# A change to a kernel

A Trainium2 kernel in raw Bass for eight cores. Each change is traced through the code before it is run; then its result is given, and at the end why.

## The inputs

From the reference program:

~~~python
kernel_name = 'mk_xattn_ffn_d1_seqx_r8_41d876'
~~~

The reference program's inputs, by name, type and shape, before any split over the cores:

~~~text
x: float32 [4, 256, 256]
ctx_1024: float32 [4, 256, 128]
L0_xattn_in_proj_w: float32 [256, 128]
L0_xattn_conv_w: float32 [256, 4]
L0_xattn_conv_b: float32 [256]
L0_xattn_x_proj_w: float32 [40, 256]
L0_xattn_dt_proj_w: float32 [256, 8]
L0_xattn_dt_proj_b: float32 [256]
L0_xattn_A_log: float32 [256, 16]
L0_xattn_D: float32 [256]
L0_ffn_wg: float32 [8, 256]
L0_ffn_gate_w: float32 [8, 256, 512]
L0_ffn_up_w: float32 [8, 256, 512]
L0_ffn_down_w: float32 [8, 512, 256]
L0_ffn_shared_gate_w: float32 [256, 512]
L0_ffn_shared_up_w: float32 [256, 512]
L0_ffn_shared_down_w: float32 [512, 256]
~~~

## The kernel

This version passes the check below. Parts that the changes do not touch are left out, as marked.

~~~python
from contextlib import ExitStack
import concourse.bass as bass
from concourse import mybir
F32 = mybir.dt.float32
F32R = mybir.dt.float32r
BF16 = mybir.dt.bfloat16
ALU = mybir.AluOpType
ACT = mybir.ActivationFunctionType
AX_X = mybir.AxisListType.X
P = 128
CORES = 8
B = 4
L = 256
OWN = 128
WIN = 2 * OWN
DM = 128
H = 256
KH = H // P
NS = 16
DR = 8
DC = 4
I = 512
IC = I // P
E = 8
EPS = 1e-5
BC = 2 * NS
R_HIGH, R_DT, R_MID, R_LOW = range(0, P, 2 * NS)
SHARED = E
NG = 4
GROUPS = NS // NG
UNITS = [(k, g) for k in range(KH) for g in range(GROUPS)]
BLOCKS = WIN // P
KINDS = 3
GATE, UP, DOWN = range(KINDS)
TAP_ORDER = [(0, 1), (0, 2), (1, 1), (0, 3), (1, 2), (1, 3)]
MAT = KH * I
EXPERTS = [SHARED] + list(range(E))
STEPS = len(EXPERTS)
RAW = 8
SPLIT = 11
BEFORE = 9
ROUND_AHEAD = 1
SPLIT_AHEAD = 1
assert IC * H == MAT and WIN == L and BLOCKS == 2
def use_order():
    order = []
    for i in range(STEPS + 2):
        if i < STEPS:
            order += [(i, GATE), (i, UP)]
        if i >= 2:
            order.append((i - 2, DOWN))
    return order
ORDER = use_order()
MATS = len(ORDER)
PLACE = {m: n for n, m in enumerate(ORDER)}
ON_VECTOR = {15, 19, 23}
C_CTX = 0
C_INW = C_CTX + DC - 1 + WIN
C_TAPS = C_INW + H
C_CONVB = C_TAPS + KH * DC
C_FIRST = C_CONVB + KH
C_XPW = C_FIRST
C_IDENT = C_XPW + KH * (P + NS)
C_SEL = C_IDENT + P
C_LIVE = C_SEL + NS
C_ALOG = C_LIVE + 1
C_D = C_ALOG + KH * NS
C_RANK = C_D + KH
C_WG = C_RANK + E
C_END = C_WG + KH * E
def build(nc, xz, xo, params, dt_w, weights, out):
    with ExitStack() as stack:
        def sb(name, shape, dt=F32):
            return stack.enter_context(nc.sbuf_tensor(name, shape, dt))
        def sem(name):
            return stack.enter_context(nc.semaphore(name))
        par = sb("par", [P, C_END])
        dtw = sb("dtw", [DR + 1, H])
        xz_sb = sb("xz_sb", [P, KH, H])
        xo_sb = sb("xo_sb", [P, H])
# ... lines 81 to 88 left out
        ident = par[:, C_IDENT:C_SEL]
# ... lines 90 to 101 left out
        conv = sb("conv", [P, KH, WIN])
        tanh_u = sb("tanh_u", [P, KH, WIN])
        u2 = sb("u2", [P, KH, WIN])
# ... lines 105 to 113 left out
        du_t = sb("du_t", [P, KH, BLOCKS, P])
        decay = [sb(f"decay{i}", [P, NG, WIN]) for i in range(2)]
        state = [sb(f"state{i}", [P, NG, WIN]) for i in range(2)]
        part = [sb(f"part{i}", [P, NG, OWN]) for i in range(2)]
        stats = sb("stats", [P, 2 * KH, 6])
        mv = sb("mv", [P, KH + 1, 2])
        neg_half_v = sb("neg_half_v", [P, KH + 1])
        lnv = sb("lnv", [P, KH + 1])
        rstd = sb("rstd", [P, KH + 1])
        nr = sb("nr", [P, KH + 1])
        root = sb("root", [P, KH + 1])
        half_root = sb("half_root", [P, KH])
        shift = sb("shift", [P, KH])
        neg_mean = sb("neg_mean", [P, KH])
        z = sb("z", [P, KH, OWN])
        gate2 = sb("gate2", [P, KH, OWN])
        gate_t = sb("gate_t", [P, H])
        xo_sum = sb("xo_sum", [P, 1])
# ... lines 132 to 143 left out
        both = sb("both", [P, E])
        wts = sb("wts", [P, E + 1])
        def flat(buf, i):
            return buf[:, :, :].rearrange("p n t -> p (n t)")[:, i * I:(i + 1) * I]
# ... lines 148 to 153 left out
        ps_drive = [stack.enter_context(nc.psum_tensor(f"drives{i}", [P, 2 * I], F32)) for i in range(2)]
        bank = [ps_drive[i // 2][:, i % 2 * I:(i % 2 + 1) * I] for i in range(4)]
        bank += [stack.enter_context(nc.psum_tensor(f"bank{i}", [P, I], F32))[:, :] for i in range(4, 8)]
        ps_conv = bank[0:2]
        ps_xdbl = bank[0]
        ps_ut = bank[1].rearrange("p (k b c) -> p k b c", k=KH, b=BLOCKS)
        ps_tanh_z = bank[2][:, 0:H].rearrange("p (k t) -> p k t", k=KH)
        ps_filler = bank[3]
        ps_step = [bank[4 + k][:, 0:BLOCKS * P].rearrange("p (b c) -> p b c", b=BLOCKS) for k in range(KH)]
        ps_c = bank[4]
        ps_gt = bank[5][:, H:]
        ps_y = [bank[5], bank[6]]
        ps_bt = bank[7][:, 0:BLOCKS * NS]
        ps_delta = bank[6:8]
        ps_filler_late = bank[1]
        ps_xct = bank[2:4]
        ps_logits = bank[3][:, 0:E]
        ps_shifted = bank[3][:, 32:32 + E]
# ... lines 172 to 179 left out
        xz_in, xo_in = sem("xz_in"), sem("xo_in")
        w_in = [sem(f"w_in{i}") for i in range(RAW)]
        out_stored = sem("out_stored")
        filler_set, eps_set, ones_set, zeros_set = sem("filler_set"), sem("eps_set"), sem("ones_set"), sem("zeros_set")
# ... lines 184 to 187 left out
        taps_done = [sem(f"taps_done{k}") for k in range(KH)]
        tanh_u_done, u_done = sem("tanh_u_done"), sem("u_done")
        xdbl_done, bt_done, ut_done = sem("xdbl_done"), sem("bt_done"), sem("ut_done")
        dt_rows_done, rows_hi_done, row_rest_done, rows_done = sem("dt_rows_done"), sem("rows_hi_done"), sem("row_rest_done"), sem("rows_done")
        b_t_done, diag_b_done = sem("b_t_done"), sem("diag_b_done")
        dtp_done, abs_done, exp_done, step_w_done, ln_done = sem("dtp_done"), sem("abs_done"), sem("exp_done"), sem("step_w_done"), sem("ln_done")
        q_done, t_done, delta_done, du_done, turned_done = sem("q_done"), sem("t_done"), sem("delta_done"), sem("du_done"), sem("turned_done")
        decay_done, drive_done, scan_done, c_done = sem("decay_done"), sem("drive_done"), sem("scan_done"), sem("c_done")
        part_done, y_done = sem("part_done"), sem("y_done")
        zstats_link, zmv_done, zn_link, z_done = sem("zstats_link"), sem("zmv_done"), sem("zn_link"), sem("z_done")
        vneg_done, shift_done, tanh_z_done, gate2_done = sem("vneg_done"), sem("shift_done"), sem("tanh_z_done"), sem("gate2_done")
        root_done, lnv_done, rstd_done = sem("root_done"), sem("lnv_done"), sem("rstd_done")
        gt_done, gate_t_done = sem("gt_done"), sem("gate_t_done")
        xo_sum_done, gated_y_done, sum0_done, mean_done = sem("xo_sum_done"), sem("gated_y_done"), sem("sum0_done"), sem("mean_done")
# ... lines 202 to 211 left out
        def lo_ready(n):
            if n in ON_VECTOR:
                return lo_vector, sum(m in ON_VECTOR for m in range(n + 1))
            return lo_pool, sum(m not in ON_VECTOR for m in range(n + 1))
        block = stack.enter_context(nc.Block())
        @block.sync
        def _(sp):
            sp.dma_start(par[:, 0:C_FIRST], params[:, 0:C_FIRST]).then_inc(par_in, 16)
            sp.dma_start(par[:, C_FIRST:], params[:, C_FIRST:]).then_inc(par2_in, 16)
            sp.dma_start(dtw[:, :], dt_w).then_inc(dtw_in, 16)
            sp.dma_start(xo_sb[:, :], xo).then_inc(xo_in, 16)
            for n, (i, m) in enumerate(ORDER):
                if n >= RAW:
                    sp.wait_ge(*lo_ready(n - RAW))
                sp.dma_start(w_raw[n % RAW][:, :], weights[EXPERTS[i], m]).then_inc(w_in[n % RAW], 16)
            sp.wait_ge(result_done, 1)
            sp.dma_start(out, result[:, :]).then_inc(out_stored, 16)
            sp.wait_ge(out_stored, 16)
        @block.tensor
        def _(pe):
            def keep_warm(count, bank_of=ps_filler, cols=I):
                for _ in range(count):
                    nc.tensor.matmul(bank_of[:, 0:cols], filler[:, 0:P], filler[:, 0:cols], start=True, stop=True)
# ... lines 235 to 242 left out
                keep_warm(2, cols=3 * P)
            def turn_u(k):
                for b in range(BLOCKS):
                    mm = nc.tensor.transpose(ps_ut[:, k, b, :], u2[:, k, b * P:(b + 1) * P], ident)
                mm.then_inc(ut_done, 1)
            pe.wait_ge(par2_in, 16)
            for k in range(KH):
                pe.wait_ge(u_done, k + 1)
                mm = nc.tensor.matmul(ps_xdbl[:, 0:WIN], xp_w[:, k, 0:P], u2[:, k, :], start=(k == 0), stop=(k == KH - 1))
                if k == 0:
                    turn_u(0)
            mm.then_inc(xdbl_done, 1)
            for b in range(BLOCKS):
                for k in range(KH):
                    mm = nc.tensor.matmul(ps_bt[:, b * NS:(b + 1) * NS], u2[:, k, b * P:(b + 1) * P], xp_w[:, k, P:P + NS],
                                          start=(b == 0 and k == 0), stop=(k == KH - 1), skip_group_check=True)
            mm.then_inc(bt_done, 1)
            pe.wait_ge(dt_rows_done, 1)
            pe.wait_ge(dtw_in, 16)
            for k in range(KH):
                for b in range(BLOCKS):
                    mm = nc.tensor.matmul(ps_step[k][:, b, :], dt_rows[:, b * P:(b + 1) * P], dtw[:, k * P:(k + 1) * P],
                                          start=(b == 0), stop=True, skip_group_check=True)
                mm.then_inc(dtp_done, 1)
            turn_u(1)
            def turn_delta(k):
                pe.wait_ge(delta_done, k + 1)
                for b in range(BLOCKS):
                    mm = nc.tensor.transpose(ps_delta[k][:, b * P:(b + 1) * P], delta_t[:, k, b, :], ident)
                mm.then_inc(turned_done, 1)
            def drives(u):
                k, g = UNITS[u]
                pe.wait_ge(diag_b_done, g + 1)
                pe.wait_ge(du_done, k + 1)
                if u >= 2:
                    pe.wait_ge(scan_done, u - 1)
                some = NG // 2
                for half in range(2):
                    to = ps_drive[1 - u % 2][:, half * I:(half + 1) * I].rearrange("p (n b t) -> p n b t", n=some, b=BLOCKS)
                    first = g * NG + half * some
                    for b in range(BLOCKS):
                        mm = nc.tensor.matmul(to[:, :, b, :], du_t[:, k, b, :], diag_b[:, b, first:first + some, :],
                                              start=(b == 0), stop=True, skip_group_check=True)
                mm.then_inc(drive_done, 1)
            def spread_c(u):
                k, g = UNITS[u]
                if u >= 1:
                    pe.wait_ge(part_done, u)
                for n in range(NG):
                    c = g * NG + n
                    mm = nc.tensor.matmul(ps_c[:, n * OWN:(n + 1) * OWN], sel[:, c:c + 1].to_broadcast([P, P]),
                                          rows[:, :], start=(n == 0), stop=True, skip_group_check=True)
                mm.then_inc(c_done, 1)
            def skip(k):
                nc.tensor.matmul(ps_y[k][:, 0:P], u2[:, k, OWN:], diag_d[:, k, :], start=True, stop=False,
                                 skip_group_check=True)
            def add_states(u):
                k, g = UNITS[u]
                pe.wait_ge(part_done, u + 1)
                for n in range(NG):
                    mm = nc.tensor.matmul(ps_y[k][:, 0:P], part[u % 2][:, n, :], ident, start=False,
                                          stop=(g == GROUPS - 1 and n == NG - 1), is_transpose=True, skip_group_check=True)
                mm.then_inc(y_done, 1)
            turn_delta(0)
            pe.wait_ge(rows_done, 1)
            pe.wait_ge(sel_done, 1)
            spread_c(0)
            pe.wait_ge(gate2_done, 1)
            drives(0)
            pe.wait_ge(b_t_done, 1)
            turn_delta(1)
            for k in range(KH):
                mm = nc.tensor.transpose(ps_gt[:, k * P:(k + 1) * P], gate2[:, k, :], ident)
            mm.then_inc(gt_done, 1)
            pe.wait_ge(du_done, KH)
            drives(1)
            pe.wait_ge(diag_d_done, 1)
            pe.wait_ge(gate_t_done, 1)
            skip(0)
            for u in range(len(UNITS)):
                if u + 2 < len(UNITS):
                    drives(u + 2)
                if u == GROUPS:
                    pe.wait_ge(decay_done, GROUPS)
                    skip(1)
                add_states(u)
                if u + 1 < len(UNITS):
                    spread_c(u + 1)
            pe.wait_ge(gated_y_done, KH)
            keep_warm(3, ps_filler_late)
            for k in range(KH):
                pe.wait_ge(xc_done, k + 1)
                nc.tensor.transpose(ps_xct[k][:, 0:P], xc[:, k * P:(k + 1) * P], ident).then_inc(xct_done, 1)
            def logits():
                pe.wait_ge(xc_t_done, KH)
                for k in range(KH):
                    mm = nc.tensor.matmul(ps_logits, xc_t[:, k, :], wg[:, k, :], start=(k == 0), stop=(k == KH - 1))
                mm.then_inc(logits_done, 1)
            def project(i, m):
                n = PLACE[i, m]
# ... lines 343 to 359 left out
            def turn(i):
                pe.wait_ge(hid_done, i + 1)
                if i >= 2:
                    pe.wait_ge(hid_lo_done, i - 1)
                else:
                    pe.wait_ge(xc_t_done, KH)
                for c in range(IC):
                    mm = nc.tensor.transpose(ps_hid[i % 2][:, c * P:(c + 1) * P], hid[i % 2][:, c * P:(c + 1) * P], ident)
                mm.then_inc(hidt_done, 1)
            def down(i):
                n = PLACE[i, DOWN]
                s = n % SPLIT
                pe.wait_ge(w_hi_done, n + 1)
                pe.wait_ge(hid_hi_done, i + 1)
                low_terms = [(hid_hi, w_lo), (hid_lo, w_hi)]
                todo = [(hid_hi, w_hi)] + (low_terms if i else low_terms[::-1])
                for a, (h, w) in enumerate(todo):
                    if w is w_lo:
                        pe.wait_ge(*lo_ready(n))
                    if h is hid_lo:
                        pe.wait_ge(hid_lo_done, i + 1)
                    for c in range(IC):
                        mm = nc.tensor.matmul(ps_out, h[i % 2][:, c, :], w[s][:, c * H:(c + 1) * H],
                                              start=(i == 0 and a == 0 and c == 0),
                                              stop=(i == STEPS - 1 and a == len(todo) - 1 and c == IC - 1),
                                              skip_group_check=True)
                mm.then_inc(mat_used, 1)
# ... lines 387 to 395 left out
                    down(i - 2)
        @block.scalar
        def _(act):
            act.dma_start(xz_sb[:, :, :], xz.rearrange("(k p) h -> p k h", p=P)).then_inc(xz_in, 16)
            def split_hi(n):
                act.wait_ge(w_in[n % RAW], 16 * (n // RAW + 1))
                if n >= SPLIT:
                    act.wait_ge(mat_used, n - SPLIT + 1)
                nc.scalar.copy(w_hi[n % SPLIT][:, :], w_raw[n % RAW][:, :]).then_inc(w_hi_done, 1)
            def variance_log(at):
                nc.scalar.activation(lnv[:, at], mv[:, at, 1], ACT.Ln, bias=eps[:, :]).then_inc(lnv_done, 1)
            def inverse_root(at, count):
                act.wait_ge(lnv_done, count)
                nc.scalar.activation(rstd[:, at], lnv[:, at], ACT.Exp, scale=-0.5).then_inc(rstd_done, 1)
            def tables(name):
                act.preload_act_table_set(name)
            tables("natural_log_exp_and_others")
            act.wait_ge(par_in, 16)
            for k in range(KH):
                act.wait_ge(xin_done, k + 1)
                nc.scalar.activation(conv[:, k, :], ps_conv[k][:, 0:WIN], ACT.Identity, bias=conv_b[:, k:k + 1],
                                     scale=taps[:, k, 0:1]).then_inc(tap0_done, 1)
            act.wait_ge(eps_set, 1)
            act.wait_ge(zmv_done, 1)
            variance_log(slice(0, KH))
            act.wait_ge(par2_in, 16)
            nc.scalar.activation(a_neg[:, :], a_log, ACT.Exp).then_inc(a_exp_done, 1)
            inverse_root(slice(0, KH), 1)
            tables("exp_and_others")
            for k in range(KH):
                act.wait_ge(taps_done[k], DC - 1)
                nc.scalar.activation(tanh_u[:, k, :], conv[:, k, :], ACT.Tanh, scale=0.5).then_inc(tanh_u_done, 1)
            act.wait_ge(shift_done, 1)
            act.wait_ge(xz_in, 16)
            for k in range(KH):
                nc.scalar.activation(ps_tanh_z[:, k, :], xz_sb[:, k, 0:OWN], ACT.Tanh, bias=shift[:, k:k + 1],
                                     scale=half_root[:, k:k + 1]).then_inc(tanh_z_done, 1)
            tables("natural_log_exp_and_others")
            act.wait_ge(dt_rows_done, 1)
            nc.scalar.mul(rows[:, :], ps_xdbl[:, OWN:WIN], 0.5).then_inc(rows_hi_done, 1)
            act.wait_ge(bt_done, 1)
            act.wait_ge(live_done, 1)
            nc.scalar.mul(b_t[:, 0, :], ps_bt[:, 0:NS], live_half[:, :])
            nc.scalar.mul(b_t[:, 1, :], ps_bt[:, NS:], 0.5).then_inc(b_t_done, 1)
            def step_size(k):
                act.wait_ge(dtp_done, k + 1)
                nc.scalar.activation(step_abs[:, k, :, :], ps_step[k], ACT.Abs).then_inc(abs_done, 1)
            def step_exp(k):
                act.wait_ge(abs_done, k + 1)
                nc.scalar.activation(step_e[:, k, :, :], step_abs[:, k, :, :], ACT.Exp, scale=-1.0).then_inc(exp_done, 1)
            def step_1e(k):
                act.wait_ge(exp_done, k + 1)
                nc.scalar.activation(step_w[:, k, :, :], step_e[:, k, :, :], ACT.Identity, bias=1.0).then_inc(step_w_done, 1)
            def step_log(k):
                act.wait_ge(exp_done, k + 1)
                nc.scalar.activation(step_ln[:, k, :, :], step_e[:, k, :, :], ACT.Ln, bias=1.0).then_inc(ln_done, 1)
            step_size(0)
            step_exp(0)
# ... lines 454 to 456 left out
            step_exp(1)
            step_1e(1)
            step_log(1)
            def decays(u):
                k, g = UNITS[u]
                if u >= 2:
                    act.wait_ge(scan_done, u - 1)
                for n in range(NG):
                    c = k * NS + g * NG + n
                    ins = nc.scalar.activation(decay[u % 2][:, n, 1:], ps_delta[k][:, 1:WIN], ACT.Exp, scale=a_neg[:, c:c + 1])
                ins.then_inc(decay_done, 1)
            act.wait_ge(zeros_set, 1)
            act.wait_ge(a_neg_done, 1)
            split = 0
            for u, (k, g) in enumerate(UNITS):
                act.wait_ge(turned_done, k + 1)
                decays(u)
                if u == 0:
                    act.wait_ge(gt_done, 1)
                    nc.scalar.mul(gate_t[:, :], ps_gt, 0.5).then_inc(gate_t_done, 1)
                else:
                    split_hi(split)
                    split += 1
            while split < BEFORE:
                split_hi(split)
                split += 1
# ... lines 483 to 511 left out
        def _(pool):
            nc.gpsimd.memset(filler[:, :], 1.0).then_inc(filler_set, 1)
            nc.gpsimd.memset(eps[:, :], EPS).then_inc(eps_set, 1)
            nc.gpsimd.memset(dt_rows[:, :], 1.0).then_inc(ones_set, 1)
            nc.gpsimd.memset(decay[0][:, :, 0:1], 0.0)
            nc.gpsimd.memset(decay[1][:, :, 0:1], 0.0).then_inc(zeros_set, 1)
            pool.wait_ge(par2_in, 16)
            nc.gpsimd.tensor_copy(sel[:, :], par[:, C_SEL:C_LIVE]).then_inc(sel_done, 1)
            nc.gpsimd.tensor_scalar(live_half[:, :], live, 0.5, None, ALU.mult).then_inc(live_done, 1)
            pool.wait_ge(a_exp_done, 1)
            nc.gpsimd.tensor_scalar(a_neg[:, :], a_neg[:, :], -1.0, None, ALU.mult).then_inc(a_neg_done, 1)
            y, v, c, r = rstd[:, 0:KH], neg_half_v[:, 0:KH], nr[:, 0:KH], root[:, 0:KH]
            pool.wait_ge(vneg_done, 1)
            pool.wait_ge(rstd_done, 1)
            nc.gpsimd.tensor_tensor(c, y, v, ALU.mult).then_inc(zn_link, 1)
            pool.wait_ge(zn_link, 1)
            nc.gpsimd.tensor_tensor(c, c, y, ALU.mult).then_inc(zn_link, 1)
            pool.wait_ge(zn_link, 2)
            nc.gpsimd.tensor_scalar(c, c, 1.5, None, ALU.add).then_inc(zn_link, 1)
            pool.wait_ge(zn_link, 3)
            nc.gpsimd.tensor_tensor(r, c, y, ALU.mult).then_inc(root_done, 1)
            pool.wait_ge(root_done, 1)
            nc.gpsimd.tensor_scalar(half_root[:, :], r, 0.5, None, ALU.mult).then_inc(zn_link, 1)
            pool.wait_ge(zn_link, 4)
            nc.gpsimd.tensor_tensor(shift[:, :], neg_mean[:, :], half_root[:, :], ALU.mult).then_inc(shift_done, 1)
            def b_diagonals(g):
                for b in range(BLOCKS):
                    ins = nc.gpsimd.tensor_tensor(diag_b[:, b, g * NG:(g + 1) * NG, :],
                                                  ident.unsqueeze(1).to_broadcast([P, NG, P]),
                                                  b_t[:, b, g * NG:(g + 1) * NG].unsqueeze(2).to_broadcast([P, NG, P]), ALU.mult)
                ins.then_inc(diag_b_done, 1)
            def split_lo(n):
                pool.wait_ge(w_hi_done, n + 1)
                nc.gpsimd.tensor_tensor(w_lo[n % SPLIT][:, :], w_raw[n % RAW][:, :], w_hi[n % SPLIT][:, :].bitcast(F32),
                                        ALU.subtract).then_inc(lo_pool, 1)
            nc.gpsimd.tensor_scalar(d_half[:, :], d_skip, 0.5, None, ALU.mult).then_inc(d_half_done, 1)
            pool.wait_ge(b_t_done, 1)
            b_diagonals(0)
            b_diagonals(1)
            pool.wait_ge(d_half_done, 1)
            nc.gpsimd.tensor_tensor(diag_d[:, :, :], ident.unsqueeze(1).to_broadcast([P, KH, P]),
                                    d_half[:, :].unsqueeze(2).to_broadcast([P, KH, P]), ALU.mult).then_inc(diag_d_done, 1)
            b_diagonals(2)
            b_diagonals(3)
            for n in range(MATS):
                if n not in ON_VECTOR:
                    split_lo(n)
        @block.vector
        def _(dve):
            links = {}
            def link(ins, chain):
                links[chain.name] = links.get(chain.name, 0) + 1
                ins.then_inc(chain, 1)
                dve.wait_ge(chain, links[chain.name])
            def split_lo(n):
                dve.wait_ge(w_hi_done, n + 1)
                nc.vector.tensor_tensor(w_lo[n % SPLIT][:, :], w_raw[n % RAW][:, :], w_hi[n % SPLIT][:, :].bitcast(F32),
                                        ALU.subtract).then_inc(lo_vector, 1)
            dve.wait_ge(xz_in, 16)
            for k in range(KH):
                ins = nc.vector.bn_stats(stats[:, k, :], xz_sb[:, k, :])
            link(ins, zstats_link)
            for k in range(KH):
                ins = nc.vector.bn_aggr(mv[:, k, :], stats[:, k, :])
            ins.then_inc(zmv_done, 1)
            def norm_terms():
                dve.wait_ge(zmv_done, 1)
                nc.vector.tensor_scalar(neg_mean[:, :], mv[:, 0:KH, 0], -1.0, None, ALU.mult)
                nc.vector.tensor_scalar(neg_half_v[:, 0:KH], mv[:, 0:KH, 1], EPS, -0.5, ALU.add, ALU.mult).then_inc(vneg_done, 1)
            for k, j in TAP_ORDER:
                if j == 1:
                    dve.wait_ge(tap0_done, k + 1)
                else:
                    dve.wait_ge(taps_done[k], j - 1)
                nc.vector.scalar_tensor_tensor(out=conv[:, k, :], in0=ps_conv[k][:, j:j + WIN],
                                               scalar=taps[:, k, j:j + 1], in1=conv[:, k, :], op0=ALU.mult,
                                               op1=ALU.add).then_inc(taps_done[k], 1)
                if (k, j) == TAP_ORDER[0]:
                    norm_terms()
            for k in range(KH):
                dve.wait_ge(tanh_u_done, k + 1)
                nc.vector.scalar_tensor_tensor(out=u2[:, k, :], in0=tanh_u[:, k, :], scalar=1.0, in1=conv[:, k, :],
                                               op0=ALU.add, op1=ALU.mult).then_inc(u_done, 1)
            dve.wait_ge(root_done, 1)
            for k in range(KH):
                ins = nc.vector.tensor_scalar(z[:, k, :], xz_sb[:, k, 0:OWN], mv[:, k, 0:1], root[:, k:k + 1],
                                              ALU.subtract, ALU.mult)
            ins.then_inc(z_done, 1)
            dve.wait_ge(ones_set, 1)
            dve.wait_ge(xdbl_done, 1)
            nc.vector.tensor_scalar(dt_rows[0:DR, :], ps_xdbl[R_DT:R_DT + DR, 0:WIN], 0.5, None, ALU.mult).then_inc(dt_rows_done, 1)
            dve.wait_ge(z_done, 1)
            dve.wait_ge(tanh_z_done, KH)
            nc.vector.scalar_tensor_tensor(out=gate2[:, :, :], in0=ps_tanh_z, scalar=1.0, in1=z[:, :, :],
                                           op0=ALU.add, op1=ALU.mult).then_inc(gate2_done, 1)
            low = slice(R_MID, P)
            rest_of = ps_xdbl[:, OWN:WIN]
            dve.wait_ge(rows_hi_done, 1)
            link(nc.vector.scalar_tensor_tensor(out=rest_of[low, :], in0=rest_of[low, :], scalar=0.5, in1=rows[low, :],
                                                op0=ALU.mult, op1=ALU.subtract), row_rest_done)
            link(nc.vector.tensor_copy(rows[low, :], rest_of[low, :]), row_rest_done)
            nc.vector.tensor_tensor(rows[R_LOW:, :], rest_of[R_LOW:, :], rows[R_LOW:, :], ALU.subtract).then_inc(rows_done, 1)
            def step_sum(k):
                dve.wait_ge(exp_done, k + 1)
                nc.vector.scalar_tensor_tensor(out=ps_step[k], in0=ps_step[k], scalar=0.0,
                                               in1=step_e[:, k, :, :], op0=ALU.max, op1=ALU.add).then_inc(q_done, 1)
            def step_rest(k):
                dve.wait_ge(step_w_done, k + 1)
                dve.wait_ge(q_done, k + 1)
                nc.vector.scalar_tensor_tensor(out=ps_step[k], in0=step_w[:, k, :, :], scalar=-1.0,
                                               in1=ps_step[k], op0=ALU.add, op1=ALU.subtract).then_inc(t_done, 1)
            def step_total(k):
                dve.wait_ge(ln_done, k + 1)
                dve.wait_ge(t_done, k + 1)
                nc.vector.tensor_tensor(delta_t[:, k, :, :], step_ln[:, k, :, :], ps_step[k],
                                        ALU.subtract).then_inc(delta_done, 1)
            def step_u(k):
                dve.wait_ge(ut_done, KH)
                dve.wait_ge(delta_done, k + 1)
                nc.vector.scalar_tensor_tensor(out=du_t[:, k, :, :], in0=ps_ut[:, k, :, :], scalar=0.5,
                                               in1=delta_t[:, k, :, :], op0=ALU.mult, op1=ALU.mult).then_inc(du_done, 1)
            def scan(u):
                dve.wait_ge(drive_done, u + 1)
                dve.wait_ge(decay_done, u + 1)
                nc.vector.tensor_tensor_scan(state[u % 2][:, :, :].rearrange("p n t -> p (n t)"),
                                             decay[u % 2][:, :, :].rearrange("p n t -> p (n t)"), ps_drive[1 - u % 2][:, :], 0.0,
                                             ALU.mult, ALU.add).then_inc(scan_done, 1)
            def parts(u):
                dve.wait_ge(c_done, u + 1)
                dve.wait_ge(scan_done, u + 1)
                if u >= 2:
                    dve.wait_ge(y_done, u - 1)
                nc.vector.tensor_tensor(part[u % 2][:, :, :], state[u % 2][:, :, OWN:],
                                        ps_c.rearrange("p (n t) -> p n t", n=NG), ALU.mult).then_inc(part_done, 1)
            def gated_y(k):
                at = slice(k * P, (k + 1) * P)
                dve.wait_ge(y_done, (k + 1) * GROUPS)
                nc.vector.scalar_tensor_tensor(out=ps_y[k][:, 0:P], in0=ps_y[k][:, 0:P], scalar=1.0, in1=gate_t[:, at],
                                               op0=ALU.mult, op1=ALU.mult, accum_out=y_sum[:, k:k + 1]).then_inc(gated_y_done, 1)
            step_sum(0)
            step_rest(0)
            step_total(0)
            step_u(0)
            step_sum(1)
            step_rest(1)
            step_total(1)
            step_u(1)
            dve.wait_ge(xo_in, 16)
            nc.vector.tensor_reduce(xo_sum[:, :], xo_sb[:, :], AX_X, ALU.add).then_inc(xo_sum_done, 1)
            dve.wait_ge(zeros_set, 1)
            for u in range(len(UNITS)):
                scan(u)
                if u == GROUPS + 1:
                    dve.wait_ge(gate_t_done, 1)
                    gated_y(0)
                parts(u)
                if u == GROUPS + 1:
                    dve.wait_ge(gated_y_done, 1)
                    dve.wait_ge(xo_sum_done, 1)
                    nc.vector.tensor_scalar(sum0[:, :], y_sum[:, 0:1], xo_sum[:, :], None, ALU.add).then_inc(sum0_done, 1)
            gated_y(1)
            dve.wait_ge(gated_y_done, KH)
            dve.wait_ge(sum0_done, 1)
            nc.vector.tensor_scalar(mean[:, :], y_sum[:, 1:2], sum0[:, :], 1.0 / H, ALU.add, ALU.mult).then_inc(mean_done, 1)
            dve.wait_ge(mean_done, 1)
            for k in range(KH):
# ... lines 678 to 706 left out
            def route(ins):
                link(ins, route_link)
# ... lines 709 to 765 left out
def kernel(x, ctx_1024, L0_xattn_in_proj_w, L0_xattn_conv_w, L0_xattn_conv_b, L0_xattn_x_proj_w,
# ... lines 767 to 771 left out
    def halves(a):
        a = np.asarray(a).reshape(-1, P, int(np.prod(np.shape(a)[1:], dtype=int)))
        return a.transpose(1, 0, 2).reshape(P, -1)
# ... lines 775 to 789 left out
    for core in range(CORES):
        batch, half = divmod(core, 2)
# ... lines 792 to 796 left out
        params = np.concatenate([
# ... lines 798 to 800 left out
            np.tile(np.arange(E, 0, -1, dtype=np.float32), (P, 1)), halves(np.asarray(L0_ffn_wg).T)], axis=1)
# ... lines 802 to 809 left out
    args = [nc.dram_tensor(name, a.shape, mybir.dt.from_np(a.dtype), kind="ExternalInput").ap()
            for name, a in in_maps[0].items()]
    args.append(nc.dram_tensor("out", (OWN, H), F32, kind="ExternalOutput").ap())
# ... lines 813 to 816 left out
~~~

## The check

Each version is built for the chip and then run in the instruction-level simulator with its race detector on. The run must end, and the outputs must be finite and agree with the reference within bounds. A version can fail by a data race, a semaphore race, a deadlock, NaN or inf, wrong values, a read of memory that it has not written, or a refusal by the build. The simulator fills memory that was never written with NaN and refuses most reads of bytes that still belong to an earlier tile. The race detector takes semaphore waits and drains, with what follows from them, as order. Queue order serves between TensorE's matmuls and transposes, except in the row-tile case below; on another engine it does not order a compute instruction's write after an earlier compute instruction's read, whatever the distance. It also counts as data races, when nothing orders them, two engines on one PSUM bank and 32-partition quadrant, reads included; two matmuls from different row tiles of one tiling mode into one bank and quadrant; and two Pool instructions in which different Q7 cores both read or both write the same 16 partitions, the cores being counted from each operand's start partition. A wait on an engine's compute instruction covers its earlier compute instructions. Most reads of SBUF or PSUM bytes last written under another tensor's name are refused, padding included.

## Change 1, to the kernel above

~~~diff
--- before.py
+++ after.py
@@ -38,9 +38,9 @@
 STEPS = len(EXPERTS)
 RAW = 8
 SPLIT = 11
-BEFORE = 9
-ROUND_AHEAD = 1
-SPLIT_AHEAD = 1
+BEFORE = 11
+ROUND_AHEAD = 0
+SPLIT_AHEAD = 0
 assert IC * H == MAT and WIN == L and BLOCKS == 2
 def use_order():
     order = []
@@ -156,16 +156,16 @@
         bank += [stack.enter_context(nc.psum_tensor(f"bank{i}", [P, I], F32))[:, :] for i in range(4, 8)]
         ps_conv = bank[0:2]
         ps_xdbl = bank[0]
-        ps_ut = bank[1].rearrange("p (k b c) -> p k b c", k=KH, b=BLOCKS)
-        ps_tanh_z = bank[2][:, 0:H].rearrange("p (k t) -> p k t", k=KH)
+        ps_ut = [bank[at][:, from_col:from_col + BLOCKS * P].rearrange("p (b c) -> p b c", b=BLOCKS)
+                 for at, from_col in ((1, 0), (7, H))]
+        ps_gt = bank[7][:, H:]
+        ps_tanh_z = ps_gt.rearrange("p (k t) -> p k t", k=KH)
         ps_filler = bank[3]
-        ps_step = [bank[4 + k][:, 0:BLOCKS * P].rearrange("p (b c) -> p b c", b=BLOCKS) for k in range(KH)]
+        ps_step = [bank[at][:, 0:BLOCKS * P].rearrange("p (b c) -> p b c", b=BLOCKS) for at in (4, 7)]
         ps_c = bank[4]
-        ps_gt = bank[5][:, H:]
         ps_y = [bank[5], bank[6]]
-        ps_bt = bank[7][:, 0:BLOCKS * NS]
+        ps_bt = bank[6][:, H:H + BLOCKS * NS]
         ps_delta = bank[6:8]
-        ps_filler_late = bank[1]
         ps_xct = bank[2:4]
         ps_logits = bank[3][:, 0:E]
         ps_shifted = bank[3][:, 32:32 + E]
@@ -192,6 +192,7 @@
         b_t_done, diag_b_done = sem("b_t_done"), sem("diag_b_done")
         dtp_done, abs_done, exp_done, step_w_done, ln_done = sem("dtp_done"), sem("abs_done"), sem("exp_done"), sem("step_w_done"), sem("ln_done")
         q_done, t_done, delta_done, du_done, turned_done = sem("q_done"), sem("t_done"), sem("delta_done"), sem("du_done"), sem("turned_done")
+        half_decay_done, half_drive_done = sem("half_decay_done"), sem("half_drive_done")
         decay_done, drive_done, scan_done, c_done = sem("decay_done"), sem("drive_done"), sem("scan_done"), sem("c_done")
         part_done, y_done = sem("part_done"), sem("y_done")
         zstats_link, zmv_done, zn_link, z_done = sem("zstats_link"), sem("zmv_done"), sem("zn_link"), sem("z_done")
@@ -219,6 +220,7 @@
             sp.dma_start(par[:, 0:C_FIRST], params[:, 0:C_FIRST]).then_inc(par_in, 16)
             sp.dma_start(par[:, C_FIRST:], params[:, C_FIRST:]).then_inc(par2_in, 16)
             sp.dma_start(dtw[:, :], dt_w).then_inc(dtw_in, 16)
+            sp.dma_start(xz_sb[:, :, :], xz.rearrange("(k p) h -> p k h", p=P)).then_inc(xz_in, 16)
             sp.dma_start(xo_sb[:, :], xo).then_inc(xo_in, 16)
             for n, (i, m) in enumerate(ORDER):
                 if n >= RAW:
@@ -243,7 +245,7 @@
                 keep_warm(2, cols=3 * P)
             def turn_u(k):
                 for b in range(BLOCKS):
-                    mm = nc.tensor.transpose(ps_ut[:, k, b, :], u2[:, k, b * P:(b + 1) * P], ident)
+                    mm = nc.tensor.transpose(ps_ut[k][:, b, :], u2[:, k, b * P:(b + 1) * P], ident)
                 mm.then_inc(ut_done, 1)
             pe.wait_ge(par2_in, 16)
             for k in range(KH):
@@ -260,13 +262,19 @@
             pe.wait_ge(dt_rows_done, 1)
             pe.wait_ge(dtw_in, 16)
             for k in range(KH):
+                if k == 1:
+                    turn_u(1)
                 for b in range(BLOCKS):
                     mm = nc.tensor.matmul(ps_step[k][:, b, :], dt_rows[:, b * P:(b + 1) * P], dtw[:, k * P:(k + 1) * P],
                                           start=(b == 0), stop=True, skip_group_check=True)
                 mm.then_inc(dtp_done, 1)
-            turn_u(1)
+            keep_warm(3)
+            for step in (exp_done, q_done, t_done):
+                pe.wait_ge(step, 1)
+                keep_warm(2)
             def turn_delta(k):
                 pe.wait_ge(delta_done, k + 1)
+                pe.wait_ge(b_t_done, 1)
                 for b in range(BLOCKS):
                     mm = nc.tensor.transpose(ps_delta[k][:, b * P:(b + 1) * P], delta_t[:, k, b, :], ident)
                 mm.then_inc(turned_done, 1)
@@ -283,6 +291,8 @@
                     for b in range(BLOCKS):
                         mm = nc.tensor.matmul(to[:, :, b, :], du_t[:, k, b, :], diag_b[:, b, first:first + some, :],
                                               start=(b == 0), stop=True, skip_group_check=True)
+                    if u == 0 and half == 0:
+                        mm.then_inc(half_drive_done, 1)
                 mm.then_inc(drive_done, 1)
             def spread_c(u):
                 k, g = UNITS[u]
@@ -304,32 +314,37 @@
                                           stop=(g == GROUPS - 1 and n == NG - 1), is_transpose=True, skip_group_check=True)
                 mm.then_inc(y_done, 1)
             turn_delta(0)
+            drives(0)
             pe.wait_ge(rows_done, 1)
             pe.wait_ge(sel_done, 1)
             spread_c(0)
-            pe.wait_ge(gate2_done, 1)
-            drives(0)
-            pe.wait_ge(b_t_done, 1)
+            drives(1)
+            pe.wait_ge(du_done, KH)
             turn_delta(1)
-            for k in range(KH):
-                mm = nc.tensor.transpose(ps_gt[:, k * P:(k + 1) * P], gate2[:, k, :], ident)
-            mm.then_inc(gt_done, 1)
-            pe.wait_ge(du_done, KH)
-            drives(1)
             pe.wait_ge(diag_d_done, 1)
-            pe.wait_ge(gate_t_done, 1)
             skip(0)
             for u in range(len(UNITS)):
                 if u + 2 < len(UNITS):
                     drives(u + 2)
+                if u == 1:
+                    pe.wait_ge(gate2_done, 1)
+                    for k in range(KH):
+                        mm = nc.tensor.transpose(ps_gt[:, k * P:(k + 1) * P], gate2[:, k, :], ident)
+                    mm.then_inc(gt_done, 1)
                 if u == GROUPS:
                     pe.wait_ge(decay_done, GROUPS)
                     skip(1)
                 add_states(u)
                 if u + 1 < len(UNITS):
                     spread_c(u + 1)
+                if u == len(UNITS) - 2:
+                    pe.wait_ge(scan_done, len(UNITS) - 1)
+                    keep_warm(5)
+                    pe.wait_ge(scan_done, len(UNITS))
+                    keep_warm(3)
+            keep_warm(1)
             pe.wait_ge(gated_y_done, KH)
-            keep_warm(3, ps_filler_late)
+            keep_warm(2)
             for k in range(KH):
                 pe.wait_ge(xc_done, k + 1)
                 nc.tensor.transpose(ps_xct[k][:, 0:P], xc[:, k * P:(k + 1) * P], ident).then_inc(xct_done, 1)
@@ -396,7 +411,6 @@
                     down(i - 2)
         @block.scalar
         def _(act):
-            act.dma_start(xz_sb[:, :, :], xz.rearrange("(k p) h -> p k h", p=P)).then_inc(xz_in, 16)
             def split_hi(n):
                 act.wait_ge(w_in[n % RAW], 16 * (n // RAW + 1))
                 if n >= SPLIT:
@@ -409,28 +423,18 @@
                 nc.scalar.activation(rstd[:, at], lnv[:, at], ACT.Exp, scale=-0.5).then_inc(rstd_done, 1)
             def tables(name):
                 act.preload_act_table_set(name)
-            tables("natural_log_exp_and_others")
+            tables("exp_and_others")
             act.wait_ge(par_in, 16)
             for k in range(KH):
                 act.wait_ge(xin_done, k + 1)
                 nc.scalar.activation(conv[:, k, :], ps_conv[k][:, 0:WIN], ACT.Identity, bias=conv_b[:, k:k + 1],
                                      scale=taps[:, k, 0:1]).then_inc(tap0_done, 1)
-            act.wait_ge(eps_set, 1)
-            act.wait_ge(zmv_done, 1)
-            variance_log(slice(0, KH))
+            for k in range(KH):
+                act.wait_ge(taps_done[k], DC - 1)
+                nc.scalar.activation(tanh_u[:, k, :], conv[:, k, :], ACT.Tanh, scale=0.5).then_inc(tanh_u_done, 1)
+            tables("natural_log_exp_and_others")
             act.wait_ge(par2_in, 16)
             nc.scalar.activation(a_neg[:, :], a_log, ACT.Exp).then_inc(a_exp_done, 1)
-            inverse_root(slice(0, KH), 1)
-            tables("exp_and_others")
-            for k in range(KH):
-                act.wait_ge(taps_done[k], DC - 1)
-                nc.scalar.activation(tanh_u[:, k, :], conv[:, k, :], ACT.Tanh, scale=0.5).then_inc(tanh_u_done, 1)
-            act.wait_ge(shift_done, 1)
-            act.wait_ge(xz_in, 16)
-            for k in range(KH):
-                nc.scalar.activation(ps_tanh_z[:, k, :], xz_sb[:, k, 0:OWN], ACT.Tanh, bias=shift[:, k:k + 1],
-                                     scale=half_root[:, k:k + 1]).then_inc(tanh_z_done, 1)
-            tables("natural_log_exp_and_others")
             act.wait_ge(dt_rows_done, 1)
             nc.scalar.mul(rows[:, :], ps_xdbl[:, OWN:WIN], 0.5).then_inc(rows_hi_done, 1)
             act.wait_ge(bt_done, 1)
@@ -457,6 +461,10 @@
             step_exp(1)
             step_1e(1)
             step_log(1)
+            act.wait_ge(eps_set, 1)
+            act.wait_ge(zmv_done, 1)
+            variance_log(slice(0, KH))
+            inverse_root(slice(0, KH), 1)
             def decays(u):
                 k, g = UNITS[u]
                 if u >= 2:
@@ -464,6 +472,8 @@
                 for n in range(NG):
                     c = k * NS + g * NG + n
                     ins = nc.scalar.activation(decay[u % 2][:, n, 1:], ps_delta[k][:, 1:WIN], ACT.Exp, scale=a_neg[:, c:c + 1])
+                    if u == 0 and n == NG // 2 - 1:
+                        ins.then_inc(half_decay_done, 1)
                 ins.then_inc(decay_done, 1)
             act.wait_ge(zeros_set, 1)
             act.wait_ge(a_neg_done, 1)
@@ -471,12 +481,22 @@
             for u, (k, g) in enumerate(UNITS):
                 act.wait_ge(turned_done, k + 1)
                 decays(u)
-                if u == 0:
+                if u == 1:
+                    tables("exp_and_others")
+                    act.wait_ge(shift_done, 1)
+                    act.wait_ge(xz_in, 16)
+                    act.wait_ge(du_done, KH)
+                    act.wait_ge(turned_done, KH)
+                    for half in range(KH):
+                        nc.scalar.activation(ps_tanh_z[:, half, :], xz_sb[:, half, 0:OWN], ACT.Tanh, bias=shift[:, half:half + 1],
+                                             scale=half_root[:, half:half + 1]).then_inc(tanh_z_done, 1)
+                elif u >= 2:
+                    split_hi(split)
+                    split += 1
+                if u == 2:
                     act.wait_ge(gt_done, 1)
                     nc.scalar.mul(gate_t[:, :], ps_gt, 0.5).then_inc(gate_t_done, 1)
-                else:
-                    split_hi(split)
-                    split += 1
+            tables("natural_log_exp_and_others")
             while split < BEFORE:
                 split_hi(split)
                 split += 1
@@ -520,20 +540,21 @@
             nc.gpsimd.tensor_scalar(live_half[:, :], live, 0.5, None, ALU.mult).then_inc(live_done, 1)
             pool.wait_ge(a_exp_done, 1)
             nc.gpsimd.tensor_scalar(a_neg[:, :], a_neg[:, :], -1.0, None, ALU.mult).then_inc(a_neg_done, 1)
-            y, v, c, r = rstd[:, 0:KH], neg_half_v[:, 0:KH], nr[:, 0:KH], root[:, 0:KH]
-            pool.wait_ge(vneg_done, 1)
-            pool.wait_ge(rstd_done, 1)
-            nc.gpsimd.tensor_tensor(c, y, v, ALU.mult).then_inc(zn_link, 1)
-            pool.wait_ge(zn_link, 1)
-            nc.gpsimd.tensor_tensor(c, c, y, ALU.mult).then_inc(zn_link, 1)
-            pool.wait_ge(zn_link, 2)
-            nc.gpsimd.tensor_scalar(c, c, 1.5, None, ALU.add).then_inc(zn_link, 1)
-            pool.wait_ge(zn_link, 3)
-            nc.gpsimd.tensor_tensor(r, c, y, ALU.mult).then_inc(root_done, 1)
-            pool.wait_ge(root_done, 1)
-            nc.gpsimd.tensor_scalar(half_root[:, :], r, 0.5, None, ALU.mult).then_inc(zn_link, 1)
-            pool.wait_ge(zn_link, 4)
-            nc.gpsimd.tensor_tensor(shift[:, :], neg_mean[:, :], half_root[:, :], ALU.mult).then_inc(shift_done, 1)
+            def z_root():
+                y, v, c, r = rstd[:, 0:KH], neg_half_v[:, 0:KH], nr[:, 0:KH], root[:, 0:KH]
+                pool.wait_ge(vneg_done, 1)
+                pool.wait_ge(rstd_done, 1)
+                nc.gpsimd.tensor_tensor(c, y, v, ALU.mult).then_inc(zn_link, 1)
+                pool.wait_ge(zn_link, 1)
+                nc.gpsimd.tensor_tensor(c, c, y, ALU.mult).then_inc(zn_link, 1)
+                pool.wait_ge(zn_link, 2)
+                nc.gpsimd.tensor_scalar(c, c, 1.5, None, ALU.add).then_inc(zn_link, 1)
+                pool.wait_ge(zn_link, 3)
+                nc.gpsimd.tensor_tensor(r, c, y, ALU.mult).then_inc(root_done, 1)
+                pool.wait_ge(root_done, 1)
+                nc.gpsimd.tensor_scalar(half_root[:, :], r, 0.5, None, ALU.mult).then_inc(zn_link, 1)
+                pool.wait_ge(zn_link, 4)
+                nc.gpsimd.tensor_tensor(shift[:, :], neg_mean[:, :], half_root[:, :], ALU.mult).then_inc(shift_done, 1)
             def b_diagonals(g):
                 for b in range(BLOCKS):
                     ins = nc.gpsimd.tensor_tensor(diag_b[:, b, g * NG:(g + 1) * NG, :],
@@ -551,6 +572,7 @@
             pool.wait_ge(d_half_done, 1)
             nc.gpsimd.tensor_tensor(diag_d[:, :, :], ident.unsqueeze(1).to_broadcast([P, KH, P]),
                                     d_half[:, :].unsqueeze(2).to_broadcast([P, KH, P]), ALU.mult).then_inc(diag_d_done, 1)
+            z_root()
             b_diagonals(2)
             b_diagonals(3)
             for n in range(MATS):
@@ -567,17 +589,6 @@
                 dve.wait_ge(w_hi_done, n + 1)
                 nc.vector.tensor_tensor(w_lo[n % SPLIT][:, :], w_raw[n % RAW][:, :], w_hi[n % SPLIT][:, :].bitcast(F32),
                                         ALU.subtract).then_inc(lo_vector, 1)
-            dve.wait_ge(xz_in, 16)
-            for k in range(KH):
-                ins = nc.vector.bn_stats(stats[:, k, :], xz_sb[:, k, :])
-            link(ins, zstats_link)
-            for k in range(KH):
-                ins = nc.vector.bn_aggr(mv[:, k, :], stats[:, k, :])
-            ins.then_inc(zmv_done, 1)
-            def norm_terms():
-                dve.wait_ge(zmv_done, 1)
-                nc.vector.tensor_scalar(neg_mean[:, :], mv[:, 0:KH, 0], -1.0, None, ALU.mult)
-                nc.vector.tensor_scalar(neg_half_v[:, 0:KH], mv[:, 0:KH, 1], EPS, -0.5, ALU.add, ALU.mult).then_inc(vneg_done, 1)
             for k, j in TAP_ORDER:
                 if j == 1:
                     dve.wait_ge(tap0_done, k + 1)
@@ -586,24 +597,23 @@
                 nc.vector.scalar_tensor_tensor(out=conv[:, k, :], in0=ps_conv[k][:, j:j + WIN],
                                                scalar=taps[:, k, j:j + 1], in1=conv[:, k, :], op0=ALU.mult,
                                                op1=ALU.add).then_inc(taps_done[k], 1)
-                if (k, j) == TAP_ORDER[0]:
-                    norm_terms()
             for k in range(KH):
                 dve.wait_ge(tanh_u_done, k + 1)
                 nc.vector.scalar_tensor_tensor(out=u2[:, k, :], in0=tanh_u[:, k, :], scalar=1.0, in1=conv[:, k, :],
                                                op0=ALU.add, op1=ALU.mult).then_inc(u_done, 1)
-            dve.wait_ge(root_done, 1)
-            for k in range(KH):
-                ins = nc.vector.tensor_scalar(z[:, k, :], xz_sb[:, k, 0:OWN], mv[:, k, 0:1], root[:, k:k + 1],
-                                              ALU.subtract, ALU.mult)
-            ins.then_inc(z_done, 1)
+            dve.wait_ge(xz_in, 16)
+            for k in range(KH):
+                ins = nc.vector.bn_stats(stats[:, k, :], xz_sb[:, k, :])
+            link(ins, zstats_link)
+            for k in range(KH):
+                ins = nc.vector.bn_aggr(mv[:, k, :], stats[:, k, :])
+            ins.then_inc(zmv_done, 1)
             dve.wait_ge(ones_set, 1)
             dve.wait_ge(xdbl_done, 1)
             nc.vector.tensor_scalar(dt_rows[0:DR, :], ps_xdbl[R_DT:R_DT + DR, 0:WIN], 0.5, None, ALU.mult).then_inc(dt_rows_done, 1)
-            dve.wait_ge(z_done, 1)
-            dve.wait_ge(tanh_z_done, KH)
-            nc.vector.scalar_tensor_tensor(out=gate2[:, :, :], in0=ps_tanh_z, scalar=1.0, in1=z[:, :, :],
-                                           op0=ALU.add, op1=ALU.mult).then_inc(gate2_done, 1)
+            dve.wait_ge(zmv_done, 1)
+            nc.vector.tensor_scalar(neg_mean[:, :], mv[:, 0:KH, 0], -1.0, None, ALU.mult)
+            nc.vector.tensor_scalar(neg_half_v[:, 0:KH], mv[:, 0:KH, 1], EPS, -0.5, ALU.add, ALU.mult).then_inc(vneg_done, 1)
             low = slice(R_MID, P)
             rest_of = ps_xdbl[:, OWN:WIN]
             dve.wait_ge(rows_hi_done, 1)
@@ -626,9 +636,9 @@
                 nc.vector.tensor_tensor(delta_t[:, k, :, :], step_ln[:, k, :, :], ps_step[k],
                                         ALU.subtract).then_inc(delta_done, 1)
             def step_u(k):
-                dve.wait_ge(ut_done, KH)
+                dve.wait_ge(ut_done, k + 1)
                 dve.wait_ge(delta_done, k + 1)
-                nc.vector.scalar_tensor_tensor(out=du_t[:, k, :, :], in0=ps_ut[:, k, :, :], scalar=0.5,
+                nc.vector.scalar_tensor_tensor(out=du_t[:, k, :, :], in0=ps_ut[k], scalar=0.5,
                                                in1=delta_t[:, k, :, :], op0=ALU.mult, op1=ALU.mult).then_inc(du_done, 1)
             def scan(u):
                 dve.wait_ge(drive_done, u + 1)
@@ -648,19 +658,46 @@
                 dve.wait_ge(y_done, (k + 1) * GROUPS)
                 nc.vector.scalar_tensor_tensor(out=ps_y[k][:, 0:P], in0=ps_y[k][:, 0:P], scalar=1.0, in1=gate_t[:, at],
                                                op0=ALU.mult, op1=ALU.mult, accum_out=y_sum[:, k:k + 1]).then_inc(gated_y_done, 1)
+            def normed_z():
+                dve.wait_ge(root_done, 1)
+                for k in range(KH):
+                    ins = nc.vector.tensor_scalar(z[:, k, :], xz_sb[:, k, 0:OWN], mv[:, k, 0:1], root[:, k:k + 1],
+                                                  ALU.subtract, ALU.mult)
+                ins.then_inc(z_done, 1)
+            def gate_of_z():
+                dve.wait_ge(z_done, 1)
+                dve.wait_ge(tanh_z_done, KH)
+                nc.vector.scalar_tensor_tensor(out=gate2[:, :, :], in0=ps_tanh_z, scalar=1.0, in1=z[:, :, :],
+                                               op0=ALU.add, op1=ALU.mult).then_inc(gate2_done, 1)
+            def first_scan(half):
+                some = slice(half * NG // 2, (half + 1) * NG // 2)
+                dve.wait_ge(*((drive_done, 1) if half else (half_drive_done, 1)))
+                dve.wait_ge(*((decay_done, 1) if half else (half_decay_done, 1)))
+                ins = nc.vector.tensor_tensor_scan(state[0][:, some, :].rearrange("p n t -> p (n t)"),
+                                                   decay[0][:, some, :].rearrange("p n t -> p (n t)"),
+                                                   ps_drive[1][:, half * I:(half + 1) * I], 0.0, ALU.mult, ALU.add)
+                if half:
+                    ins.then_inc(scan_done, 1)
             step_sum(0)
             step_rest(0)
             step_total(0)
             step_u(0)
             step_sum(1)
             step_rest(1)
+            dve.wait_ge(zeros_set, 1)
+            first_scan(0)
             step_total(1)
             step_u(1)
-            dve.wait_ge(xo_in, 16)
-            nc.vector.tensor_reduce(xo_sum[:, :], xo_sb[:, :], AX_X, ALU.add).then_inc(xo_sum_done, 1)
-            dve.wait_ge(zeros_set, 1)
-            for u in range(len(UNITS)):
+            first_scan(1)
+            parts(0)
+            for u in range(1, len(UNITS)):
                 scan(u)
+                if u == 1:
+                    normed_z()
+                if u == 2:
+                    gate_of_z()
+                    dve.wait_ge(xo_in, 16)
+                    nc.vector.tensor_reduce(xo_sum[:, :], xo_sb[:, :], AX_X, ALU.add).then_inc(xo_sum_done, 1)
                 if u == GROUPS + 1:
                     dve.wait_ge(gate_t_done, 1)
                     gated_y(0)
~~~

### Trace

1. Hunks in order.
- `BEFORE` 9→11; `ROUND_AHEAD` and `SPLIT_AHEAD` 1→0.
- PSUM map: `ps_ut[0]` bank 1 cols 0-255, `ps_ut[1]` bank 7 cols 256-511. `ps_gt` and `ps_tanh_z` share bank 7 cols 256-511. `ps_step` in banks 4, 7. `ps_bt` bank 6 cols 256-287. `ps_filler_late` gone.
- Two half semaphores; the xz DMA moves to SP.
- PE: `turn_u(1)` before step k=1, fillers, `b_t_done` in `turn_delta`, half increment in `drives(0)`, new order, gt transposes at u=1, late fillers.
- ACT: z statistics, tanh of z and `gate_t` moved, table sets moved, half increment in decays.
- Pool: `z_root` after `diag_d`.
- DVE: statistics after u2; split first scan; `normed_z`, `gate_of_z` and the xo reduce inside the loop.

2. `ps_ut[0]`, bank 1: does `turn_u(0)` overtake a tap read of `ps_conv[1]`? It follows `u_done>=1`, incremented on DVE after all six taps. A wait on an engine's compute instruction covers that engine's earlier compute instructions, and the DVE taps waited for `tap0_done` 2. Ordered.

3. Bank 6. `ps_bt` is written with `start=(b == 0 and k == 0)`. No other PE write enters bank 6 among its four matmuls, so b=1,k=0 overwrites on cleared bits and k=1 adds. ACT reads it in two muls, the second incrementing `b_t_done`. `turn_delta(0)` then writes cols 0-255 after `pe.wait_ge(b_t_done, 1)`. Decays 0..3 read bank 6; `skip(1)` waits `decay_done>=4`. Closed.

4. Bank 7, early. PE writes `ps_ut[1]`, then `ps_step[1]` with `start=(b == 0)`. Per the Trainium skill's PSUM page, the first-matmul flag clears written bits over the bank, not data, so the transposed u survives. ACT `step_size(1)` reads after `dtp_done` 2; DVE `step_sum(1)` waits `exp_done` 2, which follows `abs_done` 2. `step_rest`, `step_total` and `step_u(1)` are on DVE. PE returns with `turn_delta(1)` after `pe.wait_ge(du_done, KH)`, so the last read is over.

5. Bank 7, late: can the tanh write meet a reader or PE? ACT at u=1 waits `du_done` 2 and `turned_done` 2, covering the `ps_ut[1]` read and the delta transposes. DVE reads after `tanh_z_done` 2. Meanwhile ACT's decays(2) read bank 6. PE writes gt after `gate2_done`. ACT waits `gt_done` in trip u=2, before decays(3) and before decays(4), the first decays on bank 7. So decays(4) follows both the DVE gate read and the PE write.

6. Banks 2, 3. Tanh no longer uses bank 2, so dropping `gate2_done` before `drives(0)` removes no needed order. Early fillers write bank 3, then `drives(0)` follows on PE. Late: at u=6 `scan_done>=7` means scan(6), the last reader of `ps_drive[1]`, is complete; scan(7) reads `ps_drive[0]`, banks 0-1. All five fillers hit bank 3. Closed.

7. Banks 0, 1: `drives(1)` now precedes `du_done` 2. It follows `rows_done` (end of the `ps_xdbl` reads, ACT's covered through `rows_hi_done`) and waits `du_done>=1` (the read of `ps_ut[0]`). `ps_ut[1]` is elsewhere. Bank 4: `spread_c(0)` follows `delta_done` 1, the last use of `ps_step[0]`. Bank 5: gt left it, so dropping the `gate_t_done` wait before `skip(0)` is harmless.

8. Split scan. Half 0 covers n=0,1, flat width 512, drives cols 0-511 (bank 2), while PE may write bank 3. `half_drive_done` is on the b=1 matmul of half 0; `half_decay_done` on n=1. Column 0 zeros come from Pool, and `zeros_set` is waited. Carry: at the start of n=2 the decay is 0, so restarting from 0.0 gives the same result. Only half 1 increments `scan_done`, so counts stay 1..8, and it covers half 0 for the decays(2) overwrite. Shapes match.

9. State reuse on DVE: does scan(2) overwrite state[0] before parts(0) has read it? parts(1) stands between them and waits `c_done` 2; `spread_c(1)` had waited `part_done` 1. Ordered by semaphores. `part[0]` at parts(2) waits `y_done` 1.

10. Deadlock, start. `first_scan(0)` needs `drives(0)`: `du_done` 1, and `diag_b_done` 1 from `b_t_done`. PE's fillers wait `exp_done`, `q_done`, `t_done` at 1, all reachable from `dtp_done` 1; `dtp_done` 2 was issued earlier. Decays(0) needs `turned_done` 1, `a_neg_done` and ACT past `zmv_done`, which DVE gives before the step work. ACT's step 1 exponentials do not need `first_scan`. Then `step_u(1)` gives `du_done` 2 and PE turns delta 1.

11. Deadlock, middle. ACT u=1 needs `shift_done`: Pool `z_root` waits `vneg_done` and `rstd_done`, both issued before decays(0) on their queues or earlier. PE trip 0: `drives(2)` (`diag_b_done` 3, `scan_done` 1), `add_states(0)`, `spread_c(1)`. DVE: scan(1), `normed_z`, parts(1), scan(2), `gate_of_z`. PE trip 1: `drives(3)` needs `scan_done` 2, then `gate2_done`, gt, `add_states(1)`, `spread_c(2)`. ACT's decays(2) precedes its `gt_done` wait, so scan(2) is fed. No cycle. Last trip: PE waits `scan_done` 8; drives(7) was issued at u=5 and `spread_c(7)` before the wait. DVE reaches scan(7), then parts(7) with `c_done` 8 and `y_done` 6. Free.

12. Norm data. `neg_mean` and `neg_half_v` wait `zmv_done`; `vneg_done` covers both for Pool. `zn_link` still counts 1..4. `z` reads `root` after `root_done`; `gate_of_z` waits `z_done`. The xz load gives 16 on `xz_in` from SP, waited by both readers. Ln and Exp run with `natural_log_exp_and_others`; tanh and later Exp with `exp_and_others`, which the Trainium skill's ScalarE page lists as holding exp and tanh; the log set returns after the units.

13. Splits. Trips u=2..7 do 0..5, the while loop 6..10; all are below `SPLIT`=11, so none waits `mat_used`. split_hi(10) needs the raw slot 2 reload, which SP issues after `lo_ready(2)`, and Pool meets that from `w_hi_done` 3. How the two zeroed AHEAD constants act in the ACT and DVE tails lies in left-out lines; that other uses of `ps_filler_late` exist cannot be checked either.

14. No printed line yields a fault. The riskiest new access is the bank 7 sharing: the tanh write closes on `act.wait_ge(du_done, KH)` with `turned_done`, and decays(4) closes on `act.wait_ge(gt_done, 1)` at u=2. A pass is forecast; the residue is the unseen tail.

Verdict before the run: it passes the check (chance of passing: 86 in 100).

### Result

The version passed the check. It also gave the right result on a Trainium2 chip.

## Why change 1 passed

A near version failed with a data race:

~~~text
PsumBankConflict: PSUM bank conflict (core 0): PE WRITE(bank7) and the earlier DVE READ(bank7) both use PSUM bank 7, partitions 0-31, and nothing orders them: the earlier instruction is DVE instruction #27 and engine PE is only synchronized with DVE instructions through #26.
[cut]
~~~

From that version to this one:

~~~diff
--- before.py
+++ after.py
@@ -320,4 +320,5 @@
             spread_c(0)
             drives(1)
+            pe.wait_ge(du_done, KH)
             turn_delta(1)
             pe.wait_ge(diag_d_done, 1)
~~~

The easiest place to break is bank 7. The new map puts the second half of the turned u there, `for at, from_col in ((1, 0), (7, H))`, beside `ps_delta[1]`, which is also bank 7. `turn_delta(1)` writes columns 0-255 while `step_u(1)` reads columns 256-511. The columns differ, but the rule, which the PSUM page and the check both give, goes by bank and 32-partition quadrant.

Of the DVE's counts, `turn_delta(1)` itself waits only for `delta_done` 2, which `step_total(1)` increments; its other wait, `b_t_done`, is for an ACT instruction. `step_u(1)` is the next DVE instruction and is not covered. `pe.wait_ge(du_done, KH)` in front of `turn_delta(1)` covers it, since `step_u(1)` gives the second count.

The near version lacks exactly that line. Its message has a PE write against DVE instruction #27, with PE synchronized only through #26. The message does not name the pair, but the printed DVE block, counted from 1 without its waits, gives `step_total(1)` as 26 and `step_u(1)` as 27.

In the kernel before the change, `turn_delta(1)` also ran before the `du_done` wait. It was safe there because `ps_ut` was in bank 1. The change moves half of it into bank 7 and moves the wait forward to match.

There is no cycle: `step_u(1)` needs `ut_done` 2 and `delta_done` 2, and `turn_u(1)` stands earlier on PE.

The trace in hindsight. Step 4 decided it: it puts `turn_delta(1)` after `pe.wait_ge(du_done, KH)`, "so the last read is over". That is the line whose absence fails the near version. One label in step 11 is wrong: the wait for `scan_done` 8 stands in trip u=6, the last but one, not in the last trip. The order that it argues from holds. Step 14 ranked the bank 7 sharing highest, the bank that raced in the near run, though it named the later tanh write and `decays(4)` and not the `turn_delta(1)` write.

Step 13 left open how the zeroed `ROUND_AHEAD` and `SPLIT_AHEAD` act in the unseen tails, and whether `ps_filler_late` is used elsewhere. The simulator pass settles both for this build in the simulator, and the separate chip result shows the right output there.

To carry over. When a PSUM buffer moves into a bank that another buffer uses, check every later access to that bank and quadrant by another engine, reads included, against the last read of the moved buffer, whatever the columns, and see that that engine's wait covers that read and not only the producer of its own input.
